# Rescheduling of the group hand-over: packing moved behind the crossings and turns, and packed rows stored in three slices from the later quartets

A Trainium2 kernel in raw Bass, reviewed for correctness before it was run.

## The reference

~~~python
import numpy as np
import jax
import jax.numpy as jnp
def _softmax(x, axis=-1):
    return jax.nn.softmax(x, axis=axis)
def _gelu(x):
    return jax.nn.gelu(x, approximate=True)
def _silu(x):
    return jax.nn.silu(x)
def _sigmoid(x):
    return jax.nn.sigmoid(x)
def _layernorm(x, axis=-1, eps=1e-05):
    m = jnp.mean(x, axis=axis, keepdims=True)
    v = jnp.var(x, axis=axis, keepdims=True)
    return (x - m) / jnp.sqrt(v + eps)
def _scatter_add(tgt, idx, src, axis=0):
    return tgt.at[idx].add(src)
def _segment_sum(src, seg, n):
    return jax.ops.segment_sum(src, seg, n)
kernel_name = 'mk_rec_standalone_d1_rec_r8_078547'
def setup_inputs(seed: int=0):
    np.random.seed(seed)
    _w = jnp.asarray
    def _rec_inputs():
        import jax
        import jax.numpy as jnp
        _rk = jax.random.key(seed)
        r_inputs = -4.11716e-05 + 1 * jax.random.normal(jax.random.fold_in(_rk, 1), (2048, 64, 256), jnp.float32)
        return r_inputs
    r_inputs = _rec_inputs()
    def _L0_rec_setup():
        import jax, jax.numpy as jnp
        import numpy as np
        B, N, D = (1024, 64, 256)
        key = jax.random.key(seed)
        inputs = jax.random.normal(key, (B, N, D), dtype=jnp.float32)
        return {'inputs': inputs}
    _L0_rec_all = _L0_rec_setup()
    _L0_rec_in = {k: v for k, v in _L0_rec_all.items() if k in ()}
    del _L0_rec_all
    return {'r_inputs': r_inputs}
def reference(r_inputs):
    import jax
    import jax.numpy as jnp
    def _L0_rec_ref(inputs):
        import jax, jax.numpy as jnp
        import numpy as np
        B, N, D = (1024, 64, 256)
        Z = jnp.einsum('bnd,bmd->bnm', inputs, inputs)
        n = inputs.shape[1]
        li, lj = jnp.tril_indices(n, k=-1)
        return Z[:, li, lj]
    y = _L0_rec_ref(r_inputs)
    return y
_drawn_inputs = setup_inputs
def setup_inputs(seed=0):
    import zlib
    import numpy as np
    out = dict(_drawn_inputs(seed))
    spreads = {}
    factors = {}
    for name, (base, spread) in spreads.items():
        noise = np.random.default_rng([zlib.crc32(name.encode()), seed]).standard_normal(out[name].shape)
        drawn = base * np.exp(spread * noise) if base else spread * noise
        out[name] = jnp.asarray(drawn.astype(out[name].dtype))
    for name, factor in factors.items():
        out[name] = (out[name] * factor).astype(out[name].dtype)
    return out
~~~

## The kernel before

This version passed the check below.

~~~python
from contextlib import ExitStack
import concourse.bass as bass
from concourse import mybir
F32 = mybir.dt.float32
NOT_EQUAL = mybir.AluOpType.not_equal
PARTS = 128
HALF = PARTS // 2
BLOCK = 32
def first_column(i):
    return i * (i - 1) // 2
def is_zero(value):
    return isinstance(value, int) and value == 0
def gram_lower_triangle(nc: bass.Bass, x: bass.AP, y: bass.AP):
    BATCHES, ROWS, DIM = x.shape
    PACKED = y.shape[1]
    SIDES = 2
    RUN = DIM // 2
    KEPT = RUN // 2
    KSTEPS = KEPT // BLOCK
    PAIRS = 8
    SLOTS = PAIRS * (ROWS // BLOCK)
    GROUP_PAIRS = PARTS
    RING = 4
    TILES = GROUP_PAIRS // PAIRS
    QUARTETS = TILES // RING
    GROUPS = BATCHES // (SIDES * GROUP_PAIRS)
    PER_CHUNK = 4
    CHUNKS = ROWS // PER_CHUNK
    CHUNK_BANKS = 4
    KEEP_LAG = 2
    UNPAIR_BEHIND = (1, 2)
    UNPAIRED_FIRST = range(CHUNKS // 2)
    UNPAIRED_SECOND = range(CHUNKS // 2, CHUNKS)
    PACKERS = 2
    STORED_COLUMNS = PACKED // QUARTETS
    LAST_PIECES = (3, 7, 11, 15)
    with ExitStack() as stack:
        def sbuf(name, shape):
            return stack.enter_context(nc.sbuf_tensor(name, shape, F32))
        def psum(name, shape):
            return stack.enter_context(nc.psum_tensor(name, shape, F32))
        def semaphore(name):
            return stack.enter_context(nc.semaphore(name))
        x_in = sbuf("x_in", [PARTS, RING, SIDES, SLOTS, RUN])
        x_turned = sbuf("x_turned", [PARTS, RING, SIDES * PAIRS, KSTEPS, ROWS])
        products = sbuf("products", [PARTS, ROWS, GROUP_PAIRS])
        packed_rows = sbuf("packed_rows", [PARTS, SIDES, PACKED])
        identity = sbuf("identity", [PARTS, PARTS])
        product_banks = [psum(f"product_bank{k}", [PARTS, PAIRS, ROWS]) for k in range(RING)]
        unpaired_banks = [psum(f"unpaired_bank{k}", [PARTS, PER_CHUNK, SIDES, ROWS]) for k in range(CHUNK_BANKS)]
        low_loaded = [semaphore(f"low_loaded{k}") for k in range(RING)]
        high_loaded = [semaphore(f"high_loaded{k}") for k in range(RING)]
        crossed = semaphore("crossed")
        turned = semaphore("turned")
        multiplied = semaphore("multiplied")
        kept = semaphore("kept")
        unpaired = semaphore("unpaired")
        packed = [semaphore("packed_by_scalar"), semaphore("packed_by_vector")]
        stored = semaphore("stored")
        zeroed = semaphore("zeroed")
        identity_ready = semaphore("identity_ready")
        block = stack.enter_context(nc.Block())
        def walk(engine, quartet):
            quartet(0, 0, None)
            with engine.Fori(1, QUARTETS) as q:
                quartet(0, q, None)
            quartet(1, 0, 0)
            with engine.Fori(1, GROUPS - 1) as group:
                with engine.Fori(1, QUARTETS) as q:
                    quartet(group, q, group - 1)
                quartet(group + 1, 0, group)
            with engine.Fori(1, QUARTETS) as q:
                quartet(GROUPS - 1, q, GROUPS - 2)
        def load_tile(engine, side, first, k, loaded):
            for d_half in range(2):
                at = side * HALF + d_half * BLOCK
                source = x[bass.ds(first, PAIRS), :, d_half * RUN:(d_half + 1) * RUN].rearrange(
                    "b (h r) d -> r (b h) d", r=BLOCK)
                engine.dma_start(x_in[at:at + BLOCK, k, side], source).then_inc(loaded[k], 16)
        def loads(engine, side, loaded):
            def quartet(group, q, last_group):
                n = group * QUARTETS + q
                for k in range(RING):
                    if not is_zero(n):
                        engine.wait_ge(turned, (n * RING + k - RING) * SIDES + side + 1)
                    first = (group * SIDES + side) * GROUP_PAIRS + (q * RING + k) * PAIRS
                    load_tile(engine, side, first, k, loaded)
            walk(engine, quartet)
        def rows_of_chunk(step):
            chunk = CHUNKS - 1 - step
            return range(max(1, chunk * PER_CHUNK), (chunk + 1) * PER_CHUNK)
        def pack(engine, copy, group, steps):
            mine = 0 if engine is nc.scalar else 1
            for step in steps:
                if step % PACKERS == mine:
                    engine.wait_ge(unpaired, group * CHUNKS + step + 1)
                    for i in rows_of_chunk(step):
                        start = first_column(i)
                        last = copy(packed_rows[:, :, start:start + i],
                                    unpaired_banks[step % CHUNK_BANKS][:, i % PER_CHUNK, :, 0:i])
                    last.then_inc(packed[mine], 1)
        @block.sync
        def _(sync):
            loads(sync, 0, low_loaded)
        @block.gpsimd
        def _(pool):
            nc.gpsimd.memset(identity[:], 0.0).then_inc(zeroed, 1)
            pool.wait_ge(zeroed, 1)
            nc.gpsimd.affine_select(
                out=identity[:], in_=identity[:], compare_op=NOT_EQUAL, fill=1.0, base=0, pattern=[[-1, PARTS]],
                channel_multiplier=1).then_inc(identity_ready, 1)
            loads(pool, 1, high_loaded)
        @block.scalar
        def _(act):
            def cross(n, k):
                for side, loaded in ((0, low_loaded), (1, high_loaded)):
                    home, other = slice(side * HALF, (side + 1) * HALF), slice((1 - side) * HALF, (2 - side) * HALF)
                    act.wait_ge(loaded[k], (n + 1) * 32)
                    nc.scalar.copy(x_in[other, k, side, :, 0:KEPT],
                                   x_in[home, k, side, :, KEPT:RUN]).then_inc(crossed, 1)
            def store(group, start, columns):
                rows = y[bass.ds(group * (SIDES * GROUP_PAIRS), SIDES * GROUP_PAIRS), bass.ds(start, columns)]
                act.dma_start(rows.rearrange("(s p) c -> p s c", p=GROUP_PAIRS),
                              packed_rows[:, :, bass.ds(start, columns)]).then_inc(stored, 16)
            def quartet(group, q, last_group):
                n = group * QUARTETS + q
                if is_zero(q) and last_group is not None:
                    for k in range(RING - 1):
                        cross(n, k)
                    if not is_zero(last_group):
                        act.wait_ge(stored, last_group * (QUARTETS * 16))
                    pack(nc.scalar, nc.scalar.copy, last_group, UNPAIRED_FIRST)
                    cross(n, RING - 1)
                    pack(nc.scalar, nc.scalar.copy, last_group, UNPAIRED_SECOND)
                    for by in packed:
                        act.wait_ge(by, (last_group + 1) * (CHUNKS // PACKERS))
                else:
                    for k in range(RING):
                        cross(n, k)
                if last_group is not None:
                    store(last_group, q * STORED_COLUMNS, STORED_COLUMNS)
            walk(act, quartet)
            act.wait_ge(stored, (GROUPS - 1) * (QUARTETS * 16))
            end = PACKED
            for step in range(CHUNKS):
                pack(nc.scalar, nc.scalar.copy, GROUPS - 1, [step])
                if step in LAST_PIECES:
                    start = first_column(rows_of_chunk(step)[0])
                    for by in packed:
                        act.wait_ge(by, (GROUPS - 1) * (CHUNKS // PACKERS) + (step + 1) // PACKERS)
                    store(GROUPS - 1, start, end - start)
                    end = start
            act.wait_ge(stored, ((GROUPS - 1) * QUARTETS + len(LAST_PIECES)) * 16)
        @block.vector
        def _(dve):
            def turn(n, k):
                if not is_zero(n):
                    dve.wait_ge(multiplied, n * RING + k - RING + 1)
                for side in range(SIDES):
                    dve.wait_ge(crossed, (n * RING + k) * SIDES + side + 1)
                    nc.vector.transpose(x_turned[:, k, side * PAIRS:(side + 1) * PAIRS].rearrange("p b s (h r) -> p b h s r", r=BLOCK),
                                        x_in[:, k, side, :, 0:KEPT].rearrange("p (b h) (s r) -> p b h s r", b=PAIRS, r=BLOCK)).then_inc(turned, 1)
            def keep(n, k, tile):
                dve.wait_ge(multiplied, n * RING + k + 1)
                nc.vector.tensor_copy(products[:, :, bass.ds(tile * PAIRS, PAIRS)],
                                      product_banks[k][:].rearrange("p b i -> p i b")).then_inc(kept, 1)
            def quartet(group, q, last_group):
                n = group * QUARTETS + q
                first_quartet = is_zero(q)
                unpairing = first_quartet and last_group is not None
                if unpairing and not is_zero(last_group):
                    dve.wait_ge(stored, last_group * (QUARTETS * 16))
                for k in range(RING):
                    turn(n, k)
                    if unpairing and k == RING - 2:
                        pack(nc.vector, nc.vector.tensor_copy, last_group, UNPAIRED_FIRST)
                    if unpairing and k == RING - 1:
                        pack(nc.vector, nc.vector.tensor_copy, last_group, UNPAIRED_SECOND)
                    if k < KEEP_LAG and not is_zero(n):
                        tile = (TILES if first_quartet else q * RING) + k - KEEP_LAG
                        keep(n - 1, k - KEEP_LAG + RING, tile)
                    elif k >= KEEP_LAG and not first_quartet:
                        keep(n, k - KEEP_LAG, q * RING + k - KEEP_LAG)
                if first_quartet:
                    if last_group is not None:
                        dve.wait_ge(unpaired, (last_group + 1) * CHUNKS)
                    for k in range(RING - KEEP_LAG):
                        keep(n, k, k)
            walk(dve, quartet)
            for k in range(RING - KEEP_LAG, RING):
                keep(GROUPS * QUARTETS - 1, k, TILES - RING + k)
            dve.wait_ge(stored, (GROUPS - 1) * (QUARTETS * 16))
            pack(nc.vector, nc.vector.tensor_copy, GROUPS - 1, range(CHUNKS))
        @block.tensor
        def _(pe):
            def multiply(n, k):
                if not is_zero(n):
                    pe.wait_ge(kept, n * RING + k - RING + 1)
                for side in range(SIDES):
                    pe.wait_ge(turned, (n * RING + k) * SIDES + side + 1)
                    for pair in range(PAIRS):
                        for step in range(KSTEPS):
                            rows = x_turned[:, k, side * PAIRS + pair, step, :]
                            last = nc.tensor.matmul(product_banks[k][side * HALF:(side + 1) * HALF, pair, :],
                                                    rows, rows, start=step == 0, stop=step == KSTEPS - 1)
                last.then_inc(multiplied, 1)
            def unpair(group, step):
                if not is_zero(group) or step >= CHUNK_BANKS:
                    pe.wait_ge(packed[step % PACKERS],
                               group * (CHUNKS // PACKERS) + max(0, (step - CHUNK_BANKS) // PACKERS + 1))
                for i in rows_of_chunk(step):
                    last = nc.tensor.transpose(
                        unpaired_banks[step % CHUNK_BANKS][:, i % PER_CHUNK].rearrange("p s j -> p (s j)"),
                        products[:, i, :], identity[:])
                last.then_inc(unpaired, 1)
            def quartet(group, q, last_group):
                n = group * QUARTETS + q
                for k in range(RING):
                    multiply(n, k)
                    if is_zero(q) and last_group is not None and k in UNPAIR_BEHIND:
                        pe.wait_ge(kept, (last_group + 1) * TILES)
                        for step in UNPAIRED_FIRST if k == UNPAIR_BEHIND[0] else UNPAIRED_SECOND:
                            unpair(last_group, step)
            pe.wait_ge(identity_ready, 1)
            walk(pe, quartet)
            pe.wait_ge(kept, GROUPS * TILES)
            for step in range(CHUNKS):
                unpair(GROUPS - 1, step)
def kernel(r_inputs):
    import numpy as np
    from concourse import bacc
    from concourse.bass_utils import run_bass_kernel_spmd
    x = np.ascontiguousarray(r_inputs)
    batches, rows, _ = x.shape
    nc = bacc.Bacc("TRN2", target_bir_lowering=False, num_devices=1)
    x_dram = nc.dram_tensor("x_dram", x.shape, F32, kind="ExternalInput").ap()
    y_dram = nc.dram_tensor("y_dram", (batches, rows * (rows - 1) // 2), F32, kind="ExternalOutput").ap()
    gram_lower_triangle(nc, x_dram, y_dram)
    result = run_bass_kernel_spmd(nc, [{"x_dram": x}], core_ids=[0])
    return result.results[0]["y_dram"]
~~~

## The change

The change keeps the input pipeline moving while a finished group is unpaired. ScalarE issues all four crossings of a group's first quartet before it packs the previous group, and VectorE finishes all four turns before its share of the packing. The packed rows then leave in three equal column slices, one in each of the three remaining quartets, issued behind the second crossing once both packers have finished.

~~~diff
--- before.py
+++ after.py
@@ -31,9 +31,11 @@
     UNPAIR_BEHIND = (1, 2)
     UNPAIRED_FIRST = range(CHUNKS // 2)
     UNPAIRED_SECOND = range(CHUNKS // 2, CHUNKS)
     PACKERS = 2
-    STORED_COLUMNS = PACKED // QUARTETS
+    STORES = QUARTETS - 1
+    STORED_COLUMNS = PACKED // STORES
+    STORE_BEHIND = 1
     LAST_PIECES = (3, 7, 11, 15)
     with ExitStack() as stack:
         def sbuf(name, shape):
             return stack.enter_context(nc.sbuf_tensor(name, shape, F32))
@@ -123,25 +125,20 @@
                 act.dma_start(rows.rearrange("(s p) c -> p s c", p=GROUP_PAIRS),
                               packed_rows[:, :, bass.ds(start, columns)]).then_inc(stored, 16)
             def quartet(group, q, last_group):
                 n = group * QUARTETS + q
+                for k in range(RING):
+                    cross(n, k)
+                    if k == STORE_BEHIND and not is_zero(q) and last_group is not None:
+                        for by in packed:
+                            act.wait_ge(by, (last_group + 1) * (CHUNKS // PACKERS))
+                        store(last_group, (q - 1) * STORED_COLUMNS, STORED_COLUMNS)
                 if is_zero(q) and last_group is not None:
-                    for k in range(RING - 1):
-                        cross(n, k)
                     if not is_zero(last_group):
-                        act.wait_ge(stored, last_group * (QUARTETS * 16))
-                    pack(nc.scalar, nc.scalar.copy, last_group, UNPAIRED_FIRST)
-                    cross(n, RING - 1)
-                    pack(nc.scalar, nc.scalar.copy, last_group, UNPAIRED_SECOND)
-                    for by in packed:
-                        act.wait_ge(by, (last_group + 1) * (CHUNKS // PACKERS))
-                else:
-                    for k in range(RING):
-                        cross(n, k)
-                if last_group is not None:
-                    store(last_group, q * STORED_COLUMNS, STORED_COLUMNS)
+                        act.wait_ge(stored, last_group * (STORES * 16))
+                    pack(nc.scalar, nc.scalar.copy, last_group, range(CHUNKS))
             walk(act, quartet)
-            act.wait_ge(stored, (GROUPS - 1) * (QUARTETS * 16))
+            act.wait_ge(stored, (GROUPS - 1) * (STORES * 16))
             end = PACKED
             for step in range(CHUNKS):
                 pack(nc.scalar, nc.scalar.copy, GROUPS - 1, [step])
                 if step in LAST_PIECES:
@@ -149,9 +146,9 @@
                     for by in packed:
                         act.wait_ge(by, (GROUPS - 1) * (CHUNKS // PACKERS) + (step + 1) // PACKERS)
                     store(GROUPS - 1, start, end - start)
                     end = start
-            act.wait_ge(stored, ((GROUPS - 1) * QUARTETS + len(LAST_PIECES)) * 16)
+            act.wait_ge(stored, ((GROUPS - 1) * STORES + len(LAST_PIECES)) * 16)
         @block.vector
         def _(dve):
             def turn(n, k):
                 if not is_zero(n):
@@ -168,29 +165,26 @@
                 n = group * QUARTETS + q
                 first_quartet = is_zero(q)
                 unpairing = first_quartet and last_group is not None
                 if unpairing and not is_zero(last_group):
-                    dve.wait_ge(stored, last_group * (QUARTETS * 16))
+                    dve.wait_ge(stored, last_group * (STORES * 16))
                 for k in range(RING):
                     turn(n, k)
-                    if unpairing and k == RING - 2:
-                        pack(nc.vector, nc.vector.tensor_copy, last_group, UNPAIRED_FIRST)
-                    if unpairing and k == RING - 1:
-                        pack(nc.vector, nc.vector.tensor_copy, last_group, UNPAIRED_SECOND)
                     if k < KEEP_LAG and not is_zero(n):
                         tile = (TILES if first_quartet else q * RING) + k - KEEP_LAG
                         keep(n - 1, k - KEEP_LAG + RING, tile)
                     elif k >= KEEP_LAG and not first_quartet:
                         keep(n, k - KEEP_LAG, q * RING + k - KEEP_LAG)
                 if first_quartet:
                     if last_group is not None:
+                        pack(nc.vector, nc.vector.tensor_copy, last_group, range(CHUNKS))
                         dve.wait_ge(unpaired, (last_group + 1) * CHUNKS)
                     for k in range(RING - KEEP_LAG):
                         keep(n, k, k)
             walk(dve, quartet)
             for k in range(RING - KEEP_LAG, RING):
                 keep(GROUPS * QUARTETS - 1, k, TILES - RING + k)
-            dve.wait_ge(stored, (GROUPS - 1) * (QUARTETS * 16))
+            dve.wait_ge(stored, (GROUPS - 1) * (STORES * 16))
             pack(nc.vector, nc.vector.tensor_copy, GROUPS - 1, range(CHUNKS))
         @block.tensor
         def _(pe):
             def multiply(n, k):
~~~

## The check

The check is the build for the chip, then a run in the instruction-level simulator with its race detector on. The run must end, and the outputs must be finite and agree with the reference within bounds. The ways it can end:

A. it passes
B. a data race: two accesses to the same memory (SBUF, PSUM or DRAM) that nothing orders, a PSUM bank conflict among them
C. a semaphore race: a wait that different increments can meet, or an increment or clear that is not ordered with a wait and can change what the wait sees
D. deadlock or hang: instructions wait on each other for ever, whether the build finds the cycle, the simulator stops, or the run times out
E. NaN or inf turns up in an output or on the way
F. wrong values: finite, but they differ from the reference by more than the check allows
G. a read of memory that was never written or still holds another tile's data, or an access out of bounds
H. the build refuses the kernel: no space, an operand or instruction that the hardware rules do not allow, or a check of the builder such as low-precision accumulation
I. the chip stops the program with an error

## The review, before the run

Sizes: GROUPS = 8, QUARTETS = 4, RING = 4, TILES = 16, CHUNKS = 16, PACKED = 2016. STORES = 3 and STORED_COLUMNS = 672, so 3 × 672 = 2016 with nothing left over.

**Deadlock in the hand-over quartet (least trusted place).** Take n = 4, last_group = 0.
- On entry VectorE has kept 14 tiles. It runs turn(4,0), keep(3,2), turn(4,1), keep(3,3), which brings `kept` to 16.
- turn(4,2) and turn(4,3) need `multiplied` ≥ 15 and 16. These are products of quartet 3, which PE issues before any unpairing. They also need crossings (4,2) and (4,3), which ScalarE now issues before it packs.
- PE runs multiply(4,0) and multiply(4,1) on `kept` ≥ 13 and 14, waits for `kept` ≥ 16, then unpairs steps 0–3 freely. Steps 4–7 need one or two packs from each engine, and both engines reach `pack` without needing anything further from PE.
- multiply(4,2) needs turned tile (4,2), already done, and `kept` ≥ 15. Steps 8–15 follow the packers, and multiply(4,3) comes last.
- VectorE's keep(4,0) and keep(4,1) need `multiplied` ≥ 17 and 18, met before unpairing starts. keep(4,2) falls in the next quartet. No cycle.

**Loads.** The load of (n,k) waits for `turned` of (n-1,k). VectorE does those turns in the previous quartet, so crossing (n,3) never depends on the packing behind it.

**packed_rows, write before read.** The store reads columns written by both packers. `act.wait_ge(by, (last_group + 1) * (CHUNKS // PACKERS))` now stands inside every trip that stores, for both semaphores, each incremented 8 times per group. The old wait at q = 0 is gone, but no store is issued there any more.

**packed_rows, reuse.** Before group g is packed, 3g stores have been issued. ScalarE waits `last_group * (STORES * 16)` just before `pack`, and VectorE waits for the same value at the start of the quartet. The target equals the whole issued total, so partial increments of several DMAs cannot satisfy it early. Later stores cannot inflate the count, because they need VectorE's packs behind that wait.

**Tail.** The walk stores groups 0–6, 21 stores in all. ScalarE and VectorE wait for 21 × 16 = 336. The final wait is (21 + 4) × 16 = 400. The first tail store needs VectorE packs that follow its own wait at 336.

**Store addressing.** `(q - 1) * STORED_COLUMNS` gives 0, 672, 1344 for q = 1..3, ending at 2016. `not is_zero(q)` is true for the loop register and false for literal 0, so each of groups 0–6 gets exactly three stores. Group 0 is stored when group = 1, group 6 after the outer loop, and group 7 by the tail.

**unpaired banks.** Step s uses bank s % 4. Its previous reader has the same parity, and PE waits on that packer's semaphore. Group carry-over waits for group × 8. Safe.

**products.** New tiles are written only after `dve.wait_ge(unpaired, (last_group + 1) * CHUNKS)`, which still precedes keep(n,0). PE reads after `kept` reaches the group's 16 tiles. Safe.

**product_banks and x_turned.** Delaying keep(n,0) and keep(n,1) only holds PE at multiply(n+1,0). The existing `kept` and `multiplied` waits still protect reuse. Product and unpaired tensors are separate 2 KiB banks, eight in all, and within each bank the `multiplied` and `kept` or the `unpaired` and `packed` waits order PE against the reader, so the PSUM skill page's bank-collision rule is met.

**x_in.** A crossing follows its load, the load follows the previous turn of that slot, and the turn follows the crossing. Unchanged.

**Builder.** Multiplying by 48 and subtracting one from q resemble expressions already present (`q * 504`, `group - 1`). Shapes stay [128, 2, columns] on both sides, and SBUF allocation is unchanged.

**Numerics and initialisation.** The same fp32 matmuls, transposes and copies run on the same data. All 2016 columns are packed before the first slice leaves.

Chances: A 92%, B 2%, C 1%, D 2%, E 0.3%, F 1%, G 0.5%, H 1%, I 0.2%.

Forecast: A

## The result

The version passed the check.

## Which parts matter

Each of these was run through the same check:

- the change without its part at lines 127 to 143 (from `if is_zero(q) and last_group is not None:`) of the kernel before: was refused by the build ("IndexError: For AP AP { tensor: Py(0x7f958ab6b9c0), offset: Int(0), ap: BoxedI64Pairs([[2016, 2048], [1, 2016]]), const_val: None, runtime_checks: RuntimeChecks(None), dep_tracking_offset: None }, index DynSlice(start=RuntimeValue(val=BinaryOp(left=RuntimeValue(val=RegisterHandles(handles=(RegisterHandle(name="Activation_Activation_walk_fori_1008_i_snap_1011", engine=Activation),)), min_val=1, max_val=3, guaranteed_mod_val=0, out_of_modulus=1), right=RuntimeValue(val=672, min_val=672, max_val=672, guaranteed_mod_val=0, out_of_modulus=672), op=mult), min_")
- the change without its part at lines 153 to 153 (from `act.wait_ge(stored, ((GROUPS - 1) * QUARTETS + len(LAST_PIECES)) * 16)`) of the kernel before: deadlocked ("DeadlockException: Deadlock detected! / simulate(): machine quiescent with 5 timeline(s) still parked — deadlock: /   core 0 I-3146: parked on SemWait { wait: SyncWait { sync_type: semaphore, id: 115, ant_name: Some("stored"), wait_mode: sem_ge_imm, wait_value: Some(512), wait_reg: None }, receive_overhead_ns: 4 }")
- the change without its part at lines 172 to 178 (from `dve.wait_ge(stored, last_group * (QUARTETS * 16))`) of the kernel before: failed with a data race ("RaceCondition: Single-core race (core 0) / READ(packed_rows) without proper synchronization with prior op WRITE(packed_rows) which is DVE instruction #100, but this READ is only synchronized with DVE instructions through #87. The current op is SDMA packets on HWDGE queue of Activation (qActDynamicHW) engines 0,1,2,3,4,5,6,7,8,9,10,11,12,13,14,15 (#0 on engine 0). / Prior Instruction I-1448 : DVE TensorCopy wait:S[unpaired]>=8 out=[dt.float32@packed_rows_set+496:[[4032, 128], [2016, 2], [1, 32]]] in=[dt.float32@unpaired_bank3_set:[[512, 128], [64, 2], [1,")

## Why

Sizes: GROUPS = 8, QUARTETS = 4, RING = 4, CHUNKS = 16, PACKED = 2016, so STORES = 3 and STORED_COLUMNS = 672.

**Order at the hand-over (n = 4, `last_group` = 0).**
- ScalarE does its four `cross(n, k)` calls, then packs the even steps.
- VectorE does `turn(4,0)` to `turn(4,3)` with two keeps among them, then packs the odd steps.
- PE does `multiply(4,0)` and `multiply(4,1)`, unpairs steps 0–7, then does `multiply(4,2)`, unpairs steps 8–15, and does `multiply(4,3)`.

`turn(4,2)` and `turn(4,3)` wait for `multiplied` ≥ 15 and 16, both from quartet 3, and for crossings that ScalarE now issues ahead of its packs. No turn of this quartet waits for a pack, so both packers arrive. Step 5 of PE needs one pack from VectorE, and `multiply(4,2)` needs a turn that VectorE has already done.

VectorE's move depends on ScalarE's. Suppose VectorE packed last while ScalarE kept `cross(n, RING - 1)` behind `UNPAIRED_FIRST`. ScalarE would stop in step 6 on `unpaired` ≥ 7, ahead of crossing (4,3). VectorE would stop in `turn(4,3)` on that crossing, ahead of its first pack. PE would stop in step 5 on `packed_by_vector` ≥ 1. That ring closes by trace (not run). The first left-out version has this order but never got past the build.

**Column slices.** `store(last_group, (q - 1) * STORED_COLUMNS, STORED_COLUMNS)` covers 0, 672 and 1344, ending at 2016. The first left-out run kept `q * STORED_COLUMNS`. Its error shows a register with `max_val=3` times 672, so the last slice would start at 2016, past the row. The build refused it.

**Counts of `stored`.** The walk issues 7 × 3 = 21 stores and the tail 4, or 25 × 16 = 400. The new last wait asks for exactly 400. The second left-out run kept the old expression, (28 + 4) × 16 = 512, and the simulator found a timeline parked on `stored` with `wait_value: Some(512)`. The hand-over waits ask for `last_group * (STORES * 16)`, the whole total issued so far, so partial increments of several DMAs cannot meet them early.

**Store against packs.** `act.wait_ge(by, (last_group + 1) * (CHUNKS // PACKERS))` counts eight increments per packer per group. It is sound only if each packer packs a group once.

The third left-out run restored the two early VectorE packs, while `pack(nc.vector, nc.vector.tensor_copy, last_group, range(CHUNKS))` stayed. Each odd step was then packed twice.
- VectorE issues 10 instructions in the first quartet and 36 in the next three, 46 in all.
- The hand-over adds 8 turns, 2 keeps and 31 pack copies, ending at #87.
- The duplicate pack follows. Step 7 begins at #100 with row 32, whose first column is 496.

The tool names exactly #87, #100 and `packed_rows_set+496`. Column 496 lies in the first slice, whose store was released by the eighth increment and was not ordered with the second round.

**What the runs do not settle.** The third run combines duplicate packs with the old `stored` count, so it does not show that VectorE's later pack position is needed. Its old count would ask for 64 at `last_group` = 1 with only 48 issued, a hang by arithmetic (not run). No run removes only the `packed` wait, and no run measures speed.

## On a chip

The runs show ordering and values in the simulator; whether the new order is faster on a chip is shown by nothing here. The DMA page of the Trainium skill warns that DMAs in flight that share a semaphore can satisfy a wait early; by the code, the `stored` waits ask for the whole total issued so far, so that trap is avoided, but no chip run confirms it.

## The review in hindsight

The forecast was right. What decided it was the trip-by-trip trace of the hand-over quartet for all three engines, together with the counts 3 × 672 = 2016, 336 and 400. The left-out runs failed on the quantities the review had counted: the slice offset, the final `stored` total and the eight `packed` increments per group.

Two small flaws remain. The review says "Delaying keep(n,0) and keep(n,1) only holds PE at multiply(n+1,0)", but the change does not move these keeps behind anything new. Both versions place them after VectorE's packs and after the `unpaired` wait.

The deadlock paragraph also shows only that the new order has no cycle. It does not say that moving VectorE's packs behind all four turns required ScalarE's last crossing to move ahead of its pack of step 6, which the same trace would have shown through step 5's wait on `packed_by_vector`.

## What to carry to other kernels

When the number of DMAs per round changes, recompute every wait on their semaphore and every slice offset: here one stale total parked the run at 512 and one stale offset was refused by the build. A wait for a count of packs does not order packs issued beyond that count; a duplicate pack can then race with the consumer, as it did here. When work is moved past a semaphore hand-over, retrace every engine that takes part, because a move on one engine may depend on a move on another.
